# A change to a kernel

A Trainium2 kernel in raw Bass. Each change is traced through the code before it is run; then its result is given, and at the end why.

## The inputs

From the reference program:

~~~python
kernel_name = 'mk_xattn_ffn_d1_seqx_r8_ae4e09'
~~~

The reference program's inputs, by name, type and shape:

~~~text
x: float32 [8, 128, 128]
ctx_1024: float32 [8, 128, 128]
L0_xattn_wq: float32 [128, 128]
L0_xattn_bq: float32 [128]
L0_xattn_wk: float32 [128, 128]
L0_xattn_bk: float32 [128]
L0_xattn_wv: float32 [128, 128]
L0_xattn_bv: float32 [128]
L0_xattn_wo: float32 [128, 128]
L0_xattn_bo: float32 [128]
L0_ffn_norm_scale: float32 [128]
L0_ffn_gate_w: float32 [32, 128]
L0_ffn_gate_b: float32 [32]
L0_ffn_w1: float32 [32, 256, 128]
L0_ffn_b1: float32 [32, 256]
L0_ffn_w2: float32 [32, 128, 128]
L0_ffn_b2: float32 [32, 128]
~~~

## The kernel

This version passes the check below. Parts that the changes do not touch are left out, as marked.

~~~python
from contextlib import ExitStack
import numpy as np
import concourse.bass as bass
from concourse import mybir
F32 = mybir.dt.float32
BF16 = mybir.dt.bfloat16
I32 = mybir.dt.int32
U32 = mybir.dt.uint32
ALU = mybir.AluOpType
ACT = mybir.ActivationFunctionType
AX = mybir.AxisListType
P = 128
B = 8
D = 128
# ... lines 15 to 19 left out
K = 4
FF = 128
TOK = B * P
C = 64
UNITS = 64
# ... lines 25 to 30 left out
PE_ROWS = (1, 3, 5, 7)
# ... lines 32 to 35 left out
PARTS = ((0, 1), (1, 4), (4, 8))
ROW = D + 4
LIMIT = 7.0
ROUND = 3.0 * 2.0 ** 22
ALPHA = 1.702
EPS = 1e-5
C_ID, C_TRI, C_IOTA, C_BASE, C_CODE, C_P, C_DUMMY = 0, 128, 256, 288, 320, 352, 353
C_PAIR = C_DUMMY + TILES
C_NEXT, C_HALF, C_PART, C_MASK = C_PAIR + 1, C_PAIR + 2, C_PAIR + 3, C_PAIR + 4
C_BQ, C_BK, C_BV, C_END = C_MASK + 4, C_MASK + 8, C_MASK + 9, C_MASK + 11
# ... lines 46 to 51 stand in the diff
def fetched(q):
    return 32 * (q // U + 1) - (16 if q % U == 0 else 0)
def shape_constants(bq, bk, bv):
    c = np.zeros((P, C_END), np.float32)
    p = np.arange(P)
    c[:, C_ID:C_ID + P] = np.eye(P)
    c[:, C_TRI:C_TRI + P] = p[:, None] < p[None, :]
    c[:, C_IOTA:C_IOTA + E] = np.arange(E)
    c[:, C_BASE:C_BASE + E] = TOK * np.arange(E)
    b, k = np.meshgrid(np.arange(B), np.arange(K), indexing="ij")
    c[:, C_CODE:C_CODE + B * K] = (b * P * K + k).reshape(-1)[None, :] + K * p[:, None]
    c[:, C_P] = p
    c[:, C_DUMMY:C_DUMMY + TILES] = K * TOK + C * E + P * np.arange(TILES)[None, :] + p[:, None]
# ... lines 65 to 68 left out
    c[:, C_MASK:C_MASK + GH] = p[:, None] // DK % GH == np.arange(GH)[None, :]
    c[p, C_BQ + p // DK % GH] = bq
    c[:, C_BK] = bk
    c[:, C_BV] = bv
    c[:, C_BQF] = bq
    return c
def blank_rows():
    r = np.zeros((C, E, ROW), np.float32)
    r[:, :, D] = K * TOK + C * np.arange(E)[None, :] + np.arange(C)[:, None]
    return r
def build(nc, x, ctxT, wqkvT, woT, bo, scale, gateT, gate_b, w12T, b12, blank, consts, out):
# ... lines 80 to 84 left out
    with ctx:
# ... lines 86 to 92 left out
        wo_sb = sb("wo_sb", [P, D])
        bo_sb = sb("bo_sb", [P, D])
# ... lines 95 to 98 left out
        cst = sb("cst", [P, C_END])
# ... lines 100 to 106 left out
        tri_bf = sb("tri_bf", [P, P], BF16)
# ... lines 108 to 110 left out
        bo_full = sb("bo_full", [P, D])
# ... lines 112 to 121 left out
        qm = sb("qm", [P, B, GH, P])
# ... lines 123 to 128 left out
        mT_sb = sb("mT_sb", [P, P], BF16)
# ... lines 130 to 163 left out
        ones_e = sb("ones_e", [UNITS, E])
# ... lines 165 to 194 left out
        bank = [scores[0][:, 0:512], scores[0][:, 512:1024], scores[1][:, 0:512], scores[1][:, 512:1024]]
        bank += [ctx.enter_context(nc.psum_tensor(f"bank{i}", [P, 512], F32))[:, :] for i in range(4, 8)]
        mT_ps = [bank[4][:, 0:P], bank[6][:, 0:P]]
# ... lines 198 to 200 left out
        tT_ps = bank[5][:, 2 * P:3 * P]
        g_ps = bank[5][:, 3 * P:3 * P + E]
        rank_ps = bank[6][:, 2 * P:2 * P + E]
        bo_ps = bank[5][:, 0:P]
# ... lines 205 to 207 left out
        qa_mm = sem("qa_mm")
        qb_mm = sem("qb_mm")
        kT_mm = sem("kT_mm")
        v_mm = sem("v_mm")
        qa_done = sem("qa_done")
        qb_done = sem("qb_done")
        kT_done = sem("kT_done")
        max_done = [sem("max_done0"), sem("max_done1")]
        split_done = [sem("split_done0"), sem("split_done1")]
        bo_mm = sem("bo_mm")
        bo_done = sem("bo_done")
        mT_mm = [sem("mT_mm0"), sem("mT_mm1")]
        mT_done = [sem("mT_done0"), sem("mT_done1")]
        rows_done = sem("rows_done")
        wqkv_ld = sem("wqkv_ld")
        ln_ld = sem("ln_ld")
        wo_ld = sem("wo_ld")
# ... lines 225 to 227 left out
        const_set = sem("const_set")
        pool_set = sem("pool_set")
# ... lines 230 to 242 left out
        yT_done = sem("yT_done")
        v_done = sem("v_done")
        x_ld = [sem(f"x_ld{i}") for i in range(3)]
        c_ld = [sem(f"c_ld{i}") for i in range(3)]
        s_mm = [sem("s_mm0"), sem("s_mm1")]
        st_mm = [sem("st_mm0"), sem("st_mm1")]
        exp_done = [sem("exp_done0"), sem("exp_done1")]
        pv_mm = sem("pv_mm")
        oT_done = sem("oT_done")
# ... lines 252 to 255 left out
        onT_done = sem("onT_done")
        wo_mm = sem("wo_mm")
        x2_done = sem("x2_done")
# ... lines 259 to 267 left out
        g_done = sem("g_done")
# ... lines 269 to 274 left out
        plhot_done = sem("plhot_done")
# ... lines 276 to 331 left out
        def load_kept(engine, b):
            src = returned[0:K * TOK, :].rearrange("(b p k) d -> b p k d", k=K, p=P)
# ... lines 334 to 402 left out
        def _(pool):
            pool.memset(half_neg[:, :], -0.5).then_inc(pool_set, 1)
            pool.memset(v_ext[:, :, :, :], 0.0).then_inc(pool_set, 1)
            pool.memset(mx[:, :, :], 0.0).then_inc(pool_set, 1)
            pool.memset(rows[:, :, :, D:ROW], 0.0).then_inc(pool_set, 1)
            pool.memset(bias_tab[:, :], 0.0).then_inc(btab_set, 1)
            pool.memset(aside[:, :], 0.0).then_inc(btab_set, 1)
            pool.wait_ge(pool_set, 4)
            pool.memset(v_ext[:, :, :, DK:DK + 1], 1.0).then_inc(pool_set, 1)
            def root_one(i):
                lo, hi = PARTS[i]
                pool.wait_ge(ve1_done, i + 1)
                pool.tensor_tensor(rs1[:, lo:hi], ve1[:, lo:hi], half_neg[:, 0:hi - lo], ALU.pow).then_inc(rs1_done, 1)
            def add_bo(lo, hi):
                pool.wait_ge(bo_done, 1)
                for b in range(lo, hi):
                    pool.tensor_tensor(xbo[:, b, :], x_sb[:, b, :], bo_full[:, :], ALU.add).then_inc(xbo_done, 1)
# ... lines 420 to 424 left out
            pool.tensor_scalar(m_sum[:, :], cst[:, C_BASE:C_BASE + E], 1.0 / P, None, ALU.mult).then_inc(msum_done, 1)
            pool.tensor_scalar(less_base[:, :], cst[:, C_BASE:C_BASE + E], -1.0 / P, None, ALU.mult).then_inc(msum_done, 1)
            pool.tensor_scalar(oh_first[:, :], cst[:, C_IOTA:C_IOTA + E], cst[:, C_PART:C_PART + 1], None,
                               ALU.is_equal).then_inc(btab_set, 1)
            for i in range(3):
                pool.wait_ge(x_ld[i], 16)
# ... lines 431 to 438 left out
            def split_again():
                pool.wait_ge(s_mm[0], 4)
                pool.wait_ge(btab_part, 2)
                pool.wait_ge(bres_done, 1)
                pool.tensor_tensor(b_res[0:E, 1, :], b_res[0:E, 0, :], bias_tab[0:E, :], ALU.subtract).then_inc(bres_done, 1)
            def scatter(r, ks):
                pool.wait_ge(rows_done, r + 1)
                pool.wait_ge(pos_done, r + 1)
                pool.wait_ge(filled, 16)
                pool.wait_ge(code_set, 1)
                pool.sem_inc(pool_turn, 1)
                for k in ks:
                    pool.indirect_dma_start(
                        out=routed, out_offset=bass.IndirectOffsetOnAxis(ap=pos[:, r, k:k + 1], axis=0),
                        in_=rows[:, r, k, :], in_offset=None).then_inc(sent[r % SLOTS], 16)
            def root(c):
                if c >= 1:
                    pool.wait_ge(rows_done, c)
                    pool.wait_ge(g_done, c)
                if c < B - 2:
                    pool.wait_ge(mv2_done, c + 1)
                    pool.tensor_scalar(ve2[:, :], mv2[:, 1:2], 1.0 + EPS, EPS * EPS, ALU.mult,
                                       ALU.add).then_inc(ve2_done, 1)
                pool.wait_ge(ve2_done, c + 1)
                pool.tensor_tensor(rs2[:, :], ve2[:, :], half_neg[:, 0:1], ALU.pow).then_inc(rs2_done, 1)
# ... lines 464 to 480 stand in the diff
            root(B - 1)
            scatter(B - 2, range(K))
            scatter(B - 1, range(K))
            pool.wait_ge(ve3_done, 1)
            pool.tensor_tensor(rs3[:, :], ve3[:, :], half_neg[:, :], ALU.pow).then_inc(rs3_done, 1)
            for i, tiles in enumerate(ITEMS):
                pool.wait_ge(ysb_done, i + 1)
                pool.wait_ge(code_done, i + 1)
                pool.sem_inc(pool_turn, 1)
# ... lines 490 to 494 left out
        def _(act):
            act.dma_start(wqkv_sb[:, :], wqkvT).then_inc(wqkv_ld, 16)
            act.dma_start(cst[:, :], consts).then_inc(cst_ld, 16)
            ctx_rows = ctxT.rearrange("i (b t) -> i b t", b=B)
            act.dma_start(cT_all[:, 1:4, :], ctx_rows[:, 1:4]).then_inc(c_ld[1], 16)
            act.dma_start(bo_sb[:, :], bo.to_broadcast([P, D])).then_inc(ln_ld, 16)
            act.dma_start(sc_sb[:, :], scale.to_broadcast([P, D])).then_inc(ln_ld, 16)
            act.dma_start(gb_sb[:, :], gate_b.to_broadcast([P, E])).then_inc(ln_ld, 16)
            def copy(dst, src):
                return act.activation(dst, src, ACT.Copy)
            def by_row(src):
                return src.rearrange("p (b s) -> p b s", s=P)
            def take_y(i, src):
# ... lines 508 to 518 stand in the diff
                act.activation(kT_sb[:, lo:hi, :], by_row(src), ACT.Identity,
                               bias=cst[:, C_BK:C_BK + 1]).then_inc(kT_done, 1)
            def take_v(r):
                act.wait_ge(v_mm, max(r + 1, 2))
                copy(v_ext[:, r % 2, :, 0:DK], v_ps[:, r % 2, :].rearrange("p (h d) -> p h d", h=H)).then_inc(v_done, 1)
            def round_bias(i):
                n = (3 - i) * E
                if i == 0:
                    act.wait_ge(bias_ld, 16)
                    act.wait_ge(btab_set, 1)
                else:
                    act.wait_ge(bres_done, i)
                src = b_res[0:n, i - 1, :] if i else b_sb[:, :]
                copy(bias_tab[0:n, :], src).then_inc(btab_part, 1)
            def exp_half(half, r):
                act.wait_ge(st_mm[half], r + 1)
                act.activation(pT[:, half, :, :, :], scores[half][:, :].rearrange("p (j i s) -> p j i s", j=2, i=HP // 2),
                               ACT.Exp, scale=float(DK) ** -0.5).then_inc(exp_done[half], 1)
            take_y(0, bank[0][:, 0:P])
            act.wait_ge(cst_ld, 16)
            take_k(0, bank[4][:, 0:P])
            def take_x2(c):
                act.wait_ge(tmp_done, c + 1)
                copy(x2[:, c, :], wo_ps).then_inc(x2_done, 1)
            def write_rows(c):
                act.wait_ge(rs2_done, c + 1)
                act.activation(rows[:, c, :, 0:D], tmp[:, None, :].to_broadcast([P, K, D]), ACT.Copy,
                               scale=rs2[:, 0:1]).then_inc(rows_done, 1)
            def take_on(c):
                act.wait_ge(onT_mm, c + 1)
                copy(onT[:, :], onT_ps).then_inc(onT_done, 1)
            def take_o(b):
                act.wait_ge(pv_mm, b + 1)
                copy(oT[:, :, :], bank[7]).then_inc(oT_done, 1)
# ... lines 553 to 599 stand in the diff
            take_t(B - 2, tT_late)
            take_x2(B - 2)
            write_rows(B - 2)
            take_on(B - 1)
            take_t(B - 1, tT_late)
            take_x2(B - 1)
            write_rows(B - 1)
            act.wait_ge(wsub_done, 1)
            act.activation(ew[:, :, :], ew[:, :, :], ACT.Exp).then_inc(ew_done, 1)
            act.activation(table_ahead[:, :], half_neg[:, 0:1], ACT.Sigmoid)
            for i in range(SLOTS):
                act.wait_ge(sent[i], 16 * K * len(range(i, B, SLOTS)))
            load_starts(act, 0)
            load_starts(act, 1)
            def take_rows(i):
                act.wait_ge(xtT_mm, i + 1)
                n = len(ITEMS[i])
                copy(xtT[:, i % 2, 0:n, :], bank[4 + i % 2][:, 0:n * P].rearrange("p (h s) -> p h s", h=n)).then_inc(xtT_done, 1)
            def pstep(i):
# ... lines 619 to 621 left out
                if i >= 1:
                    for h in range(len(ITEMS[i - 1])):
                        act.wait_ge(hidT_mm, BEFORE[i - 1] + h + 1)
                        copy(hidT[:, 1 - par, h, :], bank[6 + h][:, 0:P]).then_inc(hidT_done, 1)
                if START <= i < len(ITEMS) - 1:
                    take_rows(i + 1)
                if i < len(ITEMS):
                    n = len(ITEMS[i])
                    act.wait_ge(glu_done, i + 1)
                    act.activation(sg[:, par, 0:n, :], glu[:, par, 0:n, :], ACT.Sigmoid, scale=ALPHA).then_inc(sg_done, 1)
# ... lines 632 to 642 left out
            def spread_weights(j):
                if j == 0:
                    act.wait_ge(w_done, 1)
                for m in (2 * j, 2 * j + 1):
                    r, k = m // K, m % K
                    act.activation(diag_w[:, r, k, :], ident, ACT.Copy,
                                   scale=w_all[:, PE_ROWS[r], k:k + 1]).then_inc(diag_w_done, 1)
# ... lines 650 to 663 left out
            for i, b in enumerate(PE_ROWS):
                act.wait_ge(weighed_mm, i + 1)
                copy(acc[:, b, :], bank[i][:, 0:D]).then_inc(acc_done[b], K)
                store_out(act, b)
        @block.tensor
        def _(pe):
            def busy(k, b=7):
                for _ in range(k):
                    pe.matmul(bank[b], ones_bf[:, :], ones_bf[:, None, :].to_broadcast([P, 4, P]), start=True, stop=True)
            pe.wait_ge(const_set, 1)
            busy(9)
            def turn_y(i, dst):
                lo, hi = PARTS[i]
                pe.wait_ge(y_done, hi)
                for b in range(lo, hi):
                    ins = pe.transpose(dst[:, (b - lo) * P:(b - lo + 1) * P], y_all[:, b, :], ident)
                ins.then_inc(yT_mm, 1)
            def project_k(i, dst):
# ... lines 682 to 689 stand in the diff
                pe.matmul(v_ps[:, r % 2, :], cT_all[:, r, :], wqkv_sb[:, 2 * D:3 * D], start=True, stop=True).then_inc(v_mm, 1)
            def group(g):
                return slice(32 * g, 32 * g + 32)
            def plain(g, r, j):
                return pe.matmul(bank[g][:, j * P:(j + 1) * P], qm[group(g), r, j, :], kT_sb[group(g), r, :],
                                 start=True, stop=True)
            def products(g, r):
                pe.matmul(bank[g], kT_sb[group(g), r, :], qm[group(g), r, :, :], start=True, stop=False)
# ... lines 698 to 703 stand in the diff
                    for g in other:
                        products(g, row_shifted)
                if row_plain is not None:
                    for j in range(GH):
                        for g in mine:
# ... lines 709 to 719 stand in the diff
                        ins = pe.matmul(bank[7][32 * j:32 * j + 32, (2 * half + g) * P:(2 * half + g + 1) * P],
                                        v_ext[:, par, GH * (2 * half + g) + j, :], pT[:, half, g, j, :], start=True, stop=True)
                return ins
            def turn_max(half, r):
                pe.wait_ge(split_done[half], r + 1)
                if r == 0:
                    pe.matmul(mT_ps[half][64 * half:64 * half + 64, :], mx[:, 2 * half:2 * half + 2, :], id_bf[:, :],
                              start=True, stop=True).then_inc(mT_mm[half], 1)
                else:
                    pe.matmul(mT_ps[half], mx[:, :, :], id_bf[:, :], start=True, stop=True).then_inc(mT_mm[half], 1)
            def turn_on(c):
                pe.wait_ge(on_done, c + 1)
                pe.transpose(onT_ps, on[:, :], ident).then_inc(onT_mm, 1)
            def project_o(c):
                pe.wait_ge(xbo_done, c + 1)
                pe.matmul(wo_ps, ident, xbo[:, c, :], start=True, stop=False)
                pe.wait_ge(onT_done, c + 1)
                pe.matmul(wo_ps, onT[:, :], wo_sb[:, :], start=False, stop=True).then_inc(wo_mm, 1)
            def rank(e):
                pe.wait_ge(m_done, e + 1)
                pe.wait_ge(msum_done, min(e, SUMMED) + 2)
                pe.matmul(rank_ps, tri_bf[:, :], counts_of(e), start=True, stop=False)
                for late in range(SUMMED, e):
                    pe.matmul(rank_ps, ones_bf[:, :], counts_of(late), start=False, stop=False)
                pe.matmul(rank_ps, ones_bf[:, :], m_sum[:, :], start=False, stop=True).then_inc(rank_mm, 1)
            def turn_o(b):
                pe.wait_ge(oT_done, b + 1)
                for g in range(G):
                    ins = pe.transpose(bank[4][:, g * P:(g + 1) * P], oT[:, g, :], ident)
                ins.then_inc(o_mm, 1)
            def turn_t(c, dst):
                pe.wait_ge(tmp_done, c + 1)
                pe.transpose(dst, tmp[:, :], ident).then_inc(tT_mm, 1)
            def gate(c, dst):
                pe.wait_ge(tT_done, c + 1)
                pe.matmul(dst, tT[:, :], gate_sb[:, :], start=True, stop=True).then_inc(gate_mm, 1)
            pe.wait_ge(wqkv_ld, 16)
            project_k(0, bank[4][:, 0:P])
# ... lines 758 to 843 stand in the diff
            pe.wait_ge(g_done, B - 2)
            project_o(B - 2)
            pe.wait_ge(oT_done, B - 1)
            weigh_values(0, (B - 1) % 2)
            pe.wait_ge(exp_done[1], B)
            weigh_values(1, (B - 1) % 2).then_inc(pv_mm, 1)
            turn_t(B - 2, tT_late)
            busy(1, 3)
            turn_o(B - 1)
            gate(B - 2, g_late)
            busy(2, 3)
            pe.wait_ge(plhot_done, B - 2)
            turn_on(B - 1)
            pe.wait_ge(x2_done, B - 1)
            busy(2, 3)
            project_o(B - 1)
            rank(B - 2)
            busy(3, 3)
            turn_t(B - 1, tT_late)
            busy(2, 3)
            pe.wait_ge(g_done, B - 1)
            gate(B - 1, g_late)
            busy(5, 3)
            pe.wait_ge(plhot_done, B - 1)
            rank(B - 1)
# ... lines 869 to 875 left out
            pe.wait_ge(plhot_done, B)
# ... lines 877 to 890 left out
            def bias(dst, t, cols, opens=True):
# ... lines 892 to 980 left out
        def _(dve):
            dve.memset(ones_bf[:, :], 1.0).then_inc(const_set, 1)
            dve.memset(ones_f[:, :], 1.0).then_inc(const_set, 1)
            def stats(lo, hi):
                for b in range(lo, hi):
                    dve.bn_stats(st1[:, b, :], x_sb[:, b, :]).then_inc(st1_done, 1)
            def variance(lo, hi):
                for b in range(lo, hi):
                    dve.wait_ge(st1_done, b + 1)
                    dve.bn_aggr(mv1[:, b, :], st1[:, b, :]).then_inc(mv1_done, 1)
                dve.wait_ge(mv1_done, hi)
                dve.tensor_scalar(ve1[:, lo:hi], mv1[:, lo:hi, 1], EPS, None, ALU.add).then_inc(ve1_done, 1)
            def normalise(i):
                dve.wait_ge(rs1_done, i + 1)
                for b in range(*PARTS[i]):
                    dve.tensor_scalar(y_all[:, b, :], x_sb[:, b, :], mv1[:, b, 0:1], rs1[:, b:b + 1],
                                      ALU.subtract, ALU.mult).then_inc(y_done, 1)
            def take_q(r, src, js):
                shape = [P, js.stop - js.start, P]
                dve.scalar_tensor_tensor(out=qm[:, r, js, :], in0=src[:, None, :].to_broadcast(shape),
                                         scalar=cst[:, C_BQF:C_BQF + 1],
                                         in1=cst[:, C_MASK + js.start:C_MASK + js.stop, None].to_broadcast(shape),
                                         op0=ALU.add, op1=ALU.mult).then_inc(qb_done, 1)
# ... lines 1004 to 1013 left out
            dve.wait_ge(x_ld[1], 16)
            stats(1, 4)
            variance(1, 4)
            def row_max(half, r):
                mine = slice(2 * half, 2 * half + 2)
                dve.wait_ge(s_mm[half], r + 1)
                if r >= 1:
                    dve.wait_ge(mT_mm[half], r)
                dve.tensor_reduce(mx_words[:, mine, 0:GH], scores[half][:, :].rearrange("p (g j t) -> p g j t", g=2, j=GH),
                                  AX.X, ALU.max).then_inc(max_done[half], 1)
                dve.wait_ge(max_done[half], r + 1)
                dve.tensor_tensor(mx_parts[:, mine, 0:GH, 0], mx_words[:, mine, 0:GH], mx_parts[:, mine, 0:GH, 1],
                                  ALU.subtract).then_inc(split_done[half], 1)
            def row_counts(e):
                dve.wait_ge(hot_done, e + 1)
                if e <= SUMMED:
                    dve.wait_ge(msum_done, e + 2)
                with nc.allow_low_precision(reason="sums of at most four zeros and ones are exact"):
                    dve.tensor_reduce(counts_of(e), hot[:, :, :].rearrange("p k e -> p e k"), AX.X,
                                      ALU.add).then_inc(m_done, 1)
            def row_stats(c):
                dve.wait_ge(wo_mm, c + 1)
                dve.bn_stats(st2[:, :], wo_ps).then_inc(st2_done, 1)
                dve.wait_ge(st2_done, c + 1)
                if c >= 1:
                    dve.wait_ge(ve2_done, c)
                dve.bn_aggr(mv2[:, :], st2[:, :]).then_inc(mv2_done, 1)
                if c >= B - 2:
                    dve.wait_ge(mv2_done, c + 1)
                    dve.wait_ge(rs2_done, c)
                    dve.tensor_scalar(ve2[:, :], mv2[:, 1:2], 1.0 + EPS, EPS * EPS, ALU.mult, ALU.add).then_inc(ve2_done, 1)
            def row_scaled(c):
                dve.wait_ge(mv2_done, c + 1)
                if c >= 1:
                    dve.wait_ge(tT_mm, c)
                    dve.wait_ge(rows_done, c)
                dve.scalar_tensor_tensor(out=tmp[:, :], in0=wo_ps, scalar=mv2[:, 0:1],
                                         in1=sc_sb[:, :], op0=ALU.subtract, op1=ALU.mult).then_inc(tmp_done, 1)
            def row_places(e):
                dve.wait_ge(rank_mm, e + 1)
                dve.tensor_tensor(pl_hot[:, :, :], hot[:, :, :], rank_ps[:, None, :].to_broadcast([P, K, E]),
                                  ALU.mult).then_inc(plhot_done, 1)
                dve.wait_ge(plhot_done, e + 1)
                with nc.allow_low_precision(reason="row numbers below 2**15 are exact"):
                    dve.tensor_reduce(pos[:, e, :], pl_hot[:, :, :], AX.X, ALU.add).then_inc(pos_done, 1)
            def row_values(b):
                o16 = bank[4].rearrange("p (h d) -> p h d", h=H)
                dve.wait_ge(o_mm, b + 1)
                dve.reciprocal(rden[:, :, :], o16[:, :, DK:DK + 1]).then_inc(rden_done, 1)
                dve.wait_ge(rden_done, b + 1)
                if b >= 1:
                    dve.wait_ge(onT_mm, b)
                dve.tensor_tensor(on[:, :].rearrange("p (h d) -> p h d", h=H), o16[:, :, 0:DK],
                                  rden[:, :, :].to_broadcast([P, H, DK]), ALU.mult).then_inc(on_done, 1)
            def row_choice(c, src):
                dve.wait_ge(gate_mm, c + 1)
                dve.wait_ge(rs2_done, c + 1)
                dve.scalar_tensor_tensor(out=g_sb[:, :], in0=src, scalar=rs2[:, 0:1], in1=gb_sb[:, :],
                                         op0=ALU.mult, op1=ALU.add).then_inc(g_done, 1)
                dve.wait_ge(g_done, c + 1)
                dve.sem_inc(dve_turn, 1)
                dve.max(top[:, c, :], g_sb[:, :]).then_inc(top_done, 1)
                dve.wait_ge(top_done, c + 1)
                dve.max_index(topi[:, :], top[:, c, :], g_sb[:, :]).then_inc(topi_done, 1)
                dve.wait_ge(topi_done, c + 1)
# ... lines 1079 to 1121 stand in the diff
            row_values(B - 1)
            row_choice(B - 2, g_late)
            row_counts(B - 2)
            row_stats(B - 1)
            row_scaled(B - 1)
            row_places(B - 2)
            row_choice(B - 1, g_late)
            row_counts(B - 1)
            row_places(B - 1)
            dve.tensor_tensor(ew[:, :, :], top[:, :, 0:K], top[:, :, 0:1].to_broadcast([P, B, K]),
                              ALU.subtract).then_inc(wsub_done, 1)
            dve.wait_ge(cnt_mm, 1)
            dve.tensor_scalar(share[:, :], bank[7][0:UNITS, 0:E], 1.0 / C, 0.5 / C - 0.5 - 1.0 / C, ALU.mult,
                              ALU.add).then_inc(plan_step, 1)
            dve.tensor_copy(cnt[:, :], bank[7][0:UNITS, 0:E]).then_inc(plan_step, 1)
            dve.wait_ge(plan_step, 2)
            dve.tensor_scalar(whole[:, :], share[:, :], ROUND, None, ALU.add).then_inc(plan_step, 1)
            dve.wait_ge(plan_step, 3)
            dve.tensor_scalar(nt[:, :], whole[:, :], -ROUND, 0.0, ALU.add, ALU.max).then_inc(plan_step, 1)
            dve.wait_ge(plan_step, 4)
            dve.tensor_tensor_scan(incl[:, :], ones_e[:, :], nt[:, :], 0.0, ALU.mult, ALU.add).then_inc(plan_step, 1)
            dve.wait_ge(plan_step, 5)
            dve.tensor_tensor(excl[:, :], incl[:, :], nt[:, :], ALU.subtract).then_inc(plan_step, 1)
            dve.tensor_scalar(past[:, :], incl[:, :], cst[0:UNITS, C_P:C_P + 1], None, ALU.is_le).then_inc(plan_step, 1)
            dve.wait_ge(plan_step, 7)
            dve.tensor_reduce(ecol[:, :], past[:, :], AX.X, ALU.add).then_inc(plan_step, 1)
# ... lines 1148 to 1153 left out
            dve.tensor_tensor_reduce(out=junk[:, 0, :], in0=e_hot[:, :], in1=excl[:, :], scale=1.0, scalar=0.0,
                                     op0=ALU.mult, op1=ALU.add, accum_out=base_i[:, :]).then_inc(plan_step, 1)
            dve.tensor_tensor_reduce(out=junk[:, 1, :], in0=e_hot[:, :], in1=cnt[:, :], scale=1.0, scalar=0.0,
                                     op0=ALU.mult, op1=ALU.add, accum_out=cnt_i[:, :]).then_inc(plan_step, 1)
# ... lines 1158 to 1160 left out
            dve.tensor_scalar(m_i[:, :], cnt_i[:, :], -float(C), 0.0, ALU.add, ALU.max).then_inc(plan_step, 1)
# ... lines 1162 to 1164 left out
            dve.scalar_tensor_tensor(out=plan[:, 1:2], in0=plan[:, 0:1], scalar=float(TOK), in1=r0_i[:, :],
                                     op0=ALU.mult, op1=ALU.add).then_inc(plan_step, 1)
# ... lines 1167 to 1169 left out
            dve.tensor_tensor(diag[:, :, :], cst[0:UNITS, None, C_ID:C_ID + UNITS].to_broadcast([UNITS, 4, UNITS]),
                              plan[:, :, None].to_broadcast([UNITS, 4, UNITS]), ALU.mult).then_inc(diag_done, 1)
# ... lines 1172 to 1182 left out
            for part, units in ((slice(0, C), slice(0, TILES)), (slice(C, P), slice(TILES, UNITS))):
                low, high = (bank[6][part, a * UNITS:(a + 1) * UNITS][:, units] for a in (2, 3))
                n = units.stop - units.start
                dve.tensor_scalar(inv[part, 0, 0:n], low, cst[part, C_HALF:C_HALF + 1], None, ALU.is_gt).then_inc(inv_done, 1)
# ... lines 1187 to 1273 left out
~~~

## The check

Each version is built for the chip and then run in the instruction-level simulator with its race detector on. The run must end, and the outputs must be finite and agree with the reference within bounds. A version can fail by a data race, a semaphore race, a deadlock, NaN or inf, wrong values, a read of memory that it has not written, or a refusal by the build. The simulator fills memory that was never written with NaN and refuses most reads of bytes that still belong to an earlier tile. The race detector takes semaphore waits and drains, with what follows from them, as order. Queue order serves between TensorE's matmuls and transposes, except in the row-tile case below; on another engine it does not order a compute instruction's write after an earlier compute instruction's read, whatever the distance. It also counts as data races, when nothing orders them, two engines on one PSUM bank and 32-partition quadrant, reads included; two matmuls from different row tiles of one tiling mode into one bank and quadrant; and two Pool instructions in which different Q7 cores both read or both write the same 16 partitions, the cores being counted from each operand's start partition. A wait on an engine's compute instruction covers its earlier compute instructions. Most reads of SBUF or PSUM bytes last written under another tensor's name are refused, padding included.

## Change 1, to the kernel above

~~~diff
--- before.py
+++ after.py
@@ -46,6 +46,7 @@
 C_BQF = C_MASK + 10
 GH = H // G
 SLOTS = 3
+FRONT = 4
 SUMMED = B - 3
 def sent_back(i):
     return 16 * sum(len(ITEMS[j]) for j in range(i % U, i + 1, U))
@@ -464,17 +465,17 @@
             def add_counts(r):
                 pool.wait_ge(rank_mm, r + 1)
                 pool.tensor_tensor(m_sum[:, :], m_sum[:, :], counts_of(r), ALU.add).then_inc(msum_done, 1)
-            for s in range(B):
+            root(0)
+            split_again()
+            root(1)
+            add_counts(0)
+            scatter(0, range(K))
+            for s in range(FRONT, B):
                 c, e = s - 2, s - 3
-                if e >= 0:
-                    add_counts(e)
-                    scatter(e, (0,))
-                if c >= 0:
-                    root(c)
-                if s == 2:
-                    split_again()
-                if e >= 0:
-                    scatter(e, (1, 2, 3))
+                add_counts(e)
+                scatter(e, (0,))
+                root(c)
+                scatter(e, (1, 2, 3))
             scatter(B - 3, (0,))
             root(B - 2)
             scatter(B - 3, (1, 2, 3))
@@ -508,11 +509,14 @@
                 lo, hi = PARTS[i]
                 act.wait_ge(yT_mm, i + 1)
                 copy(yT_all[:, lo:hi, :], by_row(src)).then_inc(yT_done, 1)
-            def take_q(src):
+            def take_q(j, src):
                 act.wait_ge(qa_mm, 1)
-                for j in range(GH // 2):
-                    act.activation(qm[:, 4:8, j, :], by_row(src), ACT.Identity, bias=cst[:, C_BQ + j:C_BQ + j + 1],
-                                   scale=cst[:, C_MASK + j:C_MASK + j + 1]).then_inc(qa_done, 1)
+                act.activation(qm[:, 4:8, j, :], by_row(src), ACT.Identity, bias=cst[:, C_BQ + j:C_BQ + j + 1],
+                               scale=cst[:, C_MASK + j:C_MASK + j + 1]).then_inc(qa_done, 1)
+            def take_max(half, r):
+                act.wait_ge(mT_mm[half], r + 1)
+                part = slice(64 * half, 64 * half + 64)
+                copy(mT_sb[part, :], mT_ps[half][part, :]).then_inc(mT_done[half], 1)
             def take_k(i, src):
                 lo, hi = PARTS[i]
                 act.wait_ge(kT_mm, i + 1)
@@ -553,47 +557,63 @@
             def take_t(c, src):
                 act.wait_ge(tT_mm, c + 1)
                 copy(tT[:, :], src).then_inc(tT_done, 1)
-            for s in range(B):
+            def front():
+                take_k(1, bank[6][:, P:4 * P])
+                take_k(2, bank[7])
+                take_max(0, 0)
+                take_y(1, bank[5][:, 0:3 * P])
+                exp_half(0, 0)
+                take_max(1, 0)
+                act.wait_ge(pool_set, 5)
+                take_v(0)
+                take_v(1)
+                round_bias(0)
+                exp_half(1, 0)
+                take_max(0, 1)
+                take_o(0)
+                exp_half(0, 1)
+                take_max(1, 1)
+                take_v(2)
+                exp_half(1, 1)
+                take_on(0)
+                take_y(2, bank[5])
+                take_max(0, 2)
+                take_q(0, bank[5])
+                take_o(1)
+                take_q(1, bank[5])
+                exp_half(0, 2)
+                take_max(1, 2)
+                take_v(3)
+                round_bias(1)
+                exp_half(1, 2)
+                take_on(1)
+                take_max(0, 3)
+                take_o(2)
+                take_x2(0)
+                exp_half(0, 3)
+                take_t(0, tT_ps)
+                take_max(1, 3)
+                write_rows(0)
+                take_v(4)
+                take_x2(1)
+                take_t(1, tT_ps)
+                write_rows(1)
+            front()
+            for s in range(FRONT, B):
                 a, b, c = s, s - 1, s - 2
-                if s == 0:
-                    take_y(1, bank[5][:, 0:3 * P])
-                if c >= 0:
-                    take_on(c)
-                if b >= 0:
-                    exp_half(1, b)
-                act.wait_ge(mT_mm[0], a + 1)
-                copy(mT_sb[0:64, :], mT_ps[0][0:64, :]).then_inc(mT_done[0], 1)
-                if s == 0:
-                    take_k(1, bank[6][:, P:4 * P])
-                    act.wait_ge(pool_set, 5)
-                    take_v(0)
-                    take_v(1)
-                if b >= 0:
-                    take_o(b)
-                if c >= 1:
-                    take_x2(c)
+                take_on(c)
+                exp_half(1, b)
+                take_max(0, a)
+                take_o(b)
+                take_x2(c)
                 exp_half(0, a)
-                if s == 1:
-                    take_y(2, bank[5])
-                if c >= 1:
-                    take_t(c, tT_ps)
-                act.wait_ge(mT_mm[1], a + 1)
-                copy(mT_sb[64:128, :], mT_ps[1][64:128, :]).then_inc(mT_done[1], 1)
-                if s == 0:
-                    take_k(2, bank[7])
-                    round_bias(0)
-                if c >= 1:
-                    write_rows(c)
-                if 1 <= a < B - 1:
+                take_t(c, tT_ps)
+                take_max(1, a)
+                write_rows(c)
+                if a < B - 1:
                     take_v(a + 1)
-                if s == 1:
-                    take_q(bank[5])
-                if c == 0:
-                    take_x2(c)
-                    take_t(c, tT_ps)
-                    write_rows(c)
-                if s in (2, 4):
-                    round_bias(s // 2)
+                if s == 4:
+                    round_bias(2)
             take_on(B - 2)
             exp_half(1, B - 1)
             take_o(B - 1)
@@ -682,8 +702,7 @@
                 lo, hi = PARTS[i]
                 pe.wait_ge(c_ld[i], 16)
                 pe.matmul(dst, wqkv_sb[:, D:2 * D], cT_all[:, lo:hi, :], start=True, stop=True).then_inc(kT_mm, 1)
-            def project_q(i, dst):
-                lo, hi = PARTS[i]
+            def project_q(i, lo, hi, dst):
                 pe.wait_ge(yT_done, i + 1)
                 return pe.matmul(dst, wqkv_sb[:, 0:D], yT_all[:, lo:hi, :], start=True, stop=True)
             def project_v(r):
@@ -698,6 +717,12 @@
             def shift(g, j):
                 return pe.matmul(bank[g][:, j * P:(j + 1) * P], sel[group(g), j, :], mT_sb[group(g), :],
                                  start=False, stop=j == GH - 1)
+            def shifts(half, r):
+                pe.wait_ge(mT_done[half], r + 1)
+                for j in range(GH):
+                    for g in (2 * half, 2 * half + 1):
+                        last = shift(g, j)
+                last.then_inc(st_mm[half], 1)
             def scores_block(half, row_plain, row_shifted):
                 mine, other = (2 * half, 2 * half + 1), (2 - 2 * half, 3 - 2 * half)
                 if row_shifted is not None:
@@ -709,11 +734,7 @@
                             last = plain(g, row_plain, j)
                     last.then_inc(s_mm[half], 1)
                 if row_shifted is not None:
-                    pe.wait_ge(mT_done[1 - half], row_shifted + 1)
-                    for j in range(GH):
-                        for g in other:
-                            last = shift(g, j)
-                    last.then_inc(st_mm[1 - half], 1)
+                    shifts(1 - half, row_shifted)
             def weigh_values(half, par):
                 for g in range(2):
                     for j in range(GH):
@@ -758,86 +779,113 @@
             pe.wait_ge(cst_ld, 16)
             turn_y(0, bank[0])
             busy(1)
-            project_q(0, bank[2][:, 0:P]).then_inc(qb_mm, 1)
+            project_q(0, 0, 1, bank[2][:, 0:P]).then_inc(qb_mm, 1)
             busy(2)
-            for s in range(B):
+            def front():
+                pe.wait_ge(kT_done, 1)
+                pe.wait_ge(qb_done, 1)
+                scores_block(0, 0, None)
+                scores_block(1, 0, None)
+                project_k(1, bank[6][:, P:4 * P])
+                project_k(2, bank[7])
+                pe.wait_ge(const_set, 4)
+                turn_max(0, 0)
+                for g in (0, 1):
+                    products(g, 0)
+                turn_y(1, bank[5])
+                shifts(0, 0)
+                project_q(1, 1, 2, bank[5][:, 0:P]).then_inc(qb_mm, 1)
+                project_q(1, 2, 4, bank[5][:, P:3 * P]).then_inc(qb_mm, 1)
+                pe.wait_ge(kT_done, 3)
+                turn_max(1, 0)
+                project_v(0)
+                project_v(1)
+                pe.wait_ge(qb_done, 2)
+                pe.wait_ge(exp_done[0], 1)
+                scores_block(0, 1, 0)
+                pe.wait_ge(v_done, 2)
+                weigh_values(0, 0)
+                turn_max(0, 1)
+                pe.wait_ge(exp_done[1], 1)
+                weigh_values(1, 0).then_inc(pv_mm, 1)
+                scores_block(1, 1, 1)
+                pe.wait_ge(qb_done, 4)
+                pe.wait_ge(wo_ld, 32)
+                pe.matmul(bo_ps, cst[:, C_BV:C_BV + 1].to_broadcast([P, P]), wo_sb[:, :],
+                          start=True, stop=True).then_inc(bo_mm, 1)
+                turn_o(0)
+                project_v(2)
+                turn_max(1, 1)
+                pe.wait_ge(exp_done[0], 2)
+                scores_block(0, 2, 1)
+                turn_on(0)
+                pe.wait_ge(bo_done, 1)
+                turn_y(2, bank[5])
+                pe.wait_ge(oT_done, 1)
+                pe.wait_ge(v_done, 3)
+                weigh_values(0, 1)
+                pe.wait_ge(onT_done, 1)
+                turn_max(0, 2)
+                project_q(2, 4, 8, bank[5]).then_inc(qa_mm, 1)
+                pe.wait_ge(exp_done[1], 2)
+                weigh_values(1, 1).then_inc(pv_mm, 1)
+                scores_block(1, 2, 2)
+                turn_o(1)
+                project_v(3)
+                turn_max(1, 2)
+                pe.wait_ge(exp_done[0], 3)
+                scores_block(0, 3, 2)
+                pe.wait_ge(oT_done, 2)
+                pe.wait_ge(v_done, 4)
+                weigh_values(0, 0)
+                pe.wait_ge(qa_done, 2)
+                pe.wait_ge(qb_done, 8)
+                project_o(0)
+                turn_on(1)
+                pe.wait_ge(onT_done, 2)
+                turn_max(0, 3)
+                pe.wait_ge(exp_done[1], 3)
+                weigh_values(1, 0).then_inc(pv_mm, 1)
+                scores_block(1, 3, 3)
+                pe.wait_ge(x2_done, 1)
+                turn_t(0, tT_ps)
+                turn_o(2)
+                project_v(4)
+                turn_max(1, 3)
+                gate(0, g_ps)
+                pe.wait_ge(g_done, 1)
+                project_o(1)
+                pe.wait_ge(const_set, 5)
+                pe.wait_ge(mT_done[1], 4)
+                rank(0)
+                pe.wait_ge(x2_done, 2)
+                turn_t(1, tT_ps)
+                gate(1, g_ps)
+                turn_on(2)
+            front()
+            for s in range(FRONT, B):
                 a, b, c, e = s, s - 1, s - 2, s - 3
-                if s == 0:
-                    pe.wait_ge(kT_done, 1)
-                    pe.wait_ge(qb_done, 1)
-                if s == 1:
-                    pe.wait_ge(kT_done, 2)
-                    pe.wait_ge(qb_done, 4)
-                if s == 4:
-                    pe.wait_ge(qa_done, 2)
-                    pe.wait_ge(qb_done, 8)
-                if b >= 0:
-                    pe.wait_ge(exp_done[0], b + 1)
-                scores_block(0, a, b if b >= 0 else None)
-                if e >= 0:
-                    rank(e)
-                if s == 0:
-                    scores_block(1, 0, None)
-                    turn_y(1, bank[5])
-                    project_k(1, bank[6][:, P:4 * P])
-                    project_v(0)
-                    project_v(1)
-                    pe.wait_ge(const_set, 4)
-                    turn_max(0, 0)
-                    project_q(1, bank[5][:, 0:3 * P]).then_inc(qb_mm, 1)
-                if s == 1:
-                    pe.wait_ge(const_set, 5)
-                    pe.wait_ge(wo_ld, 32)
-                    pe.matmul(bo_ps, cst[:, C_BV:C_BV + 1].to_broadcast([P, P]), wo_sb[:, :],
-                              start=True, stop=True).then_inc(bo_mm, 1)
-                    pe.wait_ge(kT_done, 3)
-                if b >= 0:
-                    if b >= 1:
-                        pe.wait_ge(oT_done, b)
-                    pe.wait_ge(v_done, b + 2 if b + 2 < B else B)
-                    weigh_values(0, b % 2)
-                if c >= 0:
-                    if c >= 1:
-                        pe.wait_ge(g_done, c)
-                        project_o(c)
-                if c == 0:
-                    pe.wait_ge(onT_done, 1)
-                if s >= 1:
-                    turn_max(0, a)
-                if b >= 0:
-                    pe.wait_ge(exp_done[1], b + 1)
-                    weigh_values(1, b % 2).then_inc(pv_mm, 1)
-                scores_block(1, a if s else None, a)
-                if s == 0:
-                    pe.wait_ge(kT_done, 2)
-                    turn_max(1, 0)
-                    pe.wait_ge(v_done, 2)
-                    project_k(2, bank[7])
-                else:
-                    if s == 1:
-                        pe.wait_ge(bo_done, 1)
-                        turn_y(2, bank[5])
-                    if c == 0:
-                        pe.wait_ge(qa_done, 2)
-                        pe.wait_ge(qb_done, 8)
-                        project_o(0)
-                    turn_o(b)
-                    if a < B - 1:
-                        project_v(a + 1)
-                    if c >= 1:
-                        pe.wait_ge(x2_done, c + 1)
-                        turn_t(c, tT_ps)
-                    if e >= 0:
-                        pe.wait_ge(plhot_done, e + 1)
-                    turn_max(1, a)
-                    if s == 1:
-                        project_q(2, bank[5]).then_inc(qa_mm, 1)
-                    if c == 0:
-                        pe.wait_ge(x2_done, 1)
-                        turn_t(c, tT_ps)
-                    if c >= 0:
-                        gate(c, g_ps)
-                    turn_on(b)
+                pe.wait_ge(exp_done[0], b + 1)
+                scores_block(0, a, b)
+                rank(e)
+                pe.wait_ge(oT_done, b)
+                pe.wait_ge(v_done, b + 2 if b + 2 < B else B)
+                weigh_values(0, b % 2)
+                pe.wait_ge(g_done, c)
+                project_o(c)
+                turn_max(0, a)
+                pe.wait_ge(exp_done[1], b + 1)
+                weigh_values(1, b % 2).then_inc(pv_mm, 1)
+                scores_block(1, a, a)
+                turn_o(b)
+                if a < B - 1:
+                    project_v(a + 1)
+                pe.wait_ge(x2_done, c + 1)
+                turn_t(c, tT_ps)
+                pe.wait_ge(plhot_done, e + 1)
+                turn_max(1, a)
+                gate(c, g_ps)
+                turn_on(b)
             scores_block(0, None, B - 1)
             pe.wait_ge(onT_done, B - 1)
             rank(B - 3)
@@ -1079,43 +1127,55 @@
                 dve.tensor_tensor(hot[:, :, :], cst[:, None, C_IOTA:C_IOTA + E].to_broadcast([P, K, E]),
                                   topi[:, 0:K, None].to_broadcast([P, K, E]), ALU.is_equal).then_inc(hot_done, 1)
             dve.wait_ge(pool_set, 4)
-            for s in range(B):
+            def front():
+                row_max(0, 0)
+                normalise(1)
+                row_max(1, 0)
+                for r in (1, 2):
+                    dve.wait_ge(qb_mm, r + 1)
+                    take_q(r, bank[5][:, (r - 1) * P:r * P], slice(0, GH))
+                row_max(0, 1)
+                take_q(3, bank[5][:, 2 * P:3 * P], slice(0, GH))
+                dve.wait_ge(x_ld[2], 16)
+                stats(4, 8)
+                variance(4, 8)
+                row_max(1, 1)
+                dve.wait_ge(bo_mm, 1)
+                dve.wait_ge(ln_ld, 48)
+                dve.tensor_tensor(bo_full[:, :], bo_ps, bo_sb[:, :], ALU.add).then_inc(bo_done, 1)
+                row_values(0)
+                normalise(2)
+                row_max(0, 2)
+                dve.tensor_copy(tri_bf[:, :], cst[:, C_TRI:C_TRI + P]).then_inc(const_set, 1)
+                dve.memset(ones_e[:, :], 1.0).then_inc(const_set, 1)
+                row_max(1, 2)
+                row_values(1)
+                dve.wait_ge(qa_done, 2)
+                for r in range(4, 8):
+                    take_q(r, bank[5][:, (r - 4) * P:(r - 3) * P], slice(GH // 2, GH))
+                row_max(0, 3)
+                row_stats(0)
+                row_scaled(0)
+                row_max(1, 3)
+                row_choice(0, g_ps)
+                row_counts(0)
+                row_values(2)
+                row_stats(1)
+                row_scaled(1)
+                row_places(0)
+                row_choice(1, g_ps)
+                row_counts(1)
+            front()
+            for s in range(FRONT, B):
                 a, b, c, e = s, s - 1, s - 2, s - 3
                 row_max(0, a)
-                if s == 0:
-                    normalise(1)
-                if s == 1:
-                    dve.wait_ge(bo_mm, 1)
-                    dve.wait_ge(ln_ld, 48)
-                    dve.tensor_tensor(bo_full[:, :], bo_ps, bo_sb[:, :], ALU.add).then_inc(bo_done, 1)
-                    normalise(2)
-                if s == 2:
-                    dve.wait_ge(qa_done, 2)
-                    for r in range(4, 8):
-                        take_q(r, bank[5][:, (r - 4) * P:(r - 3) * P], slice(GH // 2, GH))
-                if e >= 0:
-                    row_places(e)
-                if c >= 1:
-                    row_stats(c)
-                    row_scaled(c)
+                row_places(e)
+                row_stats(c)
+                row_scaled(c)
                 row_max(1, a)
-                if c == 0:
-                    row_stats(c)
-                    row_scaled(c)
-                if s == 0:
-                    dve.wait_ge(qb_mm, 2)
-                    for r in range(1, 4):
-                        take_q(r, bank[5][:, (r - 1) * P:r * P], slice(0, GH))
-                    dve.wait_ge(x_ld[2], 16)
-                    stats(4, 8)
-                    variance(4, 8)
-                    dve.tensor_copy(tri_bf[:, :], cst[:, C_TRI:C_TRI + P]).then_inc(const_set, 1)
-                    dve.memset(ones_e[:, :], 1.0).then_inc(const_set, 1)
-                if b >= 0:
-                    row_values(b)
-                if c >= 0:
-                    row_choice(c, g_ps)
-                    row_counts(c)
+                row_values(b)
+                row_choice(c, g_ps)
+                row_counts(c)
             row_places(B - 3)
             row_stats(B - 2)
             row_scaled(B - 2)
~~~

### Trace

1. The hunks, in order.
   - Constants: `FRONT = 4` is added.
   - Pool: turns 0 to 3 are unrolled as `root(0)`, `split_again()`, `root(1)`, `add_counts(0)`, `scatter(0)`. The loop then runs s = 4..7.
   - ACT: `take_q` takes one j, and a new `take_max` copies half of `mT_ps`. A `front()` replaces turns 0..3 and touches banks 4 to 7, scores, `qm`, `pT` and `oT`.
   - PE helpers: `project_q` gets explicit `lo, hi`, and `shifts` is factored out.
   - PE `front()`: `project_k(1)` and `project_k(2)` move earlier. The middle query projection splits into two matmuls on bank 5, each with an increment of `qb_mm`.
   - DVE `front()`: `take_q(1)`, `take_q(2)` and `take_q(3)` are spread out with waits `qb_mm >= r + 1`. The tri and ones writes move later.

2. PE opening. `scores_block(0, 0, None)` needs `kT_done` 1 and `qb_done` 1. ACT's `take_k(0)` gives the first. The DVE step for row 0 lies in left-out lines. `s_mm[0]` = 1 and `s_mm[1]` = 1 follow. `project_k(1)` writes bank 6 and `project_k(2)` writes bank 7, giving `kT_mm` 2 and 3. ACT's first two steps, `take_k(1)` and `take_k(2)`, wait for exactly those values.

3. May `products(0, 0)` overwrite bank 0 while DVE reads the row maxima? `turn_max(0, 0)` first waits `split_done[0]` >= 1. That comes from the DVE tensor_tensor issued behind a wait on `max_done[0]` >= 1, so the reduce has finished. This is ordered.

4. Bank 5 before the projections. `turn_y(1, bank[5])` waits `y_done` 4, which `normalise(1)` supplies after `row_max(0, 0)`. ACT's `take_y(1)` waits `yT_mm` 2, reads columns 0:3P and raises `yT_done` to 2. Both new `project_q(1, ...)` calls wait `yT_done` >= 2, so ACT's read of bank 5 is over before either matmul.

5. `qb_mm` values. `project_q(0, 0, 1, bank[2][:, 0:P])` makes 1. `project_q(1, 1, 2, bank[5][:, 0:P])` makes 2. `project_q(1, 2, 4, bank[5][:, P:3 * P])` makes 3. The shapes agree: one row gives P columns and two rows give 2P.

6. DVE takes `for r in (1, 2)`: `dve.wait_ge(qb_mm, r + 1)`, then `take_q(r, bank[5][:, (r - 1) * P:r * P], ...)`.
   - For r = 1 the wait is for 2, met when the first bank 5 matmul ends.
   - The instruction then reads `bank[5][:, 0:P]` on all 128 partitions.
   - Does anything hold the second matmul, which writes `bank[5][:, P:3 * P]`, away from that read? The columns differ, but all 512 fp32 columns are one 2 KiB bank, and both accesses cover all four quadrants.

7. Orders in one direction: the second matmul before the read. That would need a DVE wait for `qb_mm` >= 3 or a later PE increment. DVE's earlier waits in `front()` are `s_mm[0]` 1, `rs1_done` 2 and `s_mm[1]` 1. Both score increments come from PE blocks issued before either projection. None covers the matmul.

8. Orders in the other direction: the read before the second matmul. Its only wait is `yT_done` >= 2. PE's first wait on that read is `pe.wait_ge(qb_done, 2)`, after `turn_max(1, 0)` and both `project_v` calls, hence behind the second matmul. Nothing orders the pair. The PSUM page of the Trainium skill says that a TensorE write and a VectorE read on one bank and quadrant at once raise a collision even at disjoint columns.

9. The removed code is a useful comparison: one matmul wrote 0:3P with `qb_mm` 2, and DVE waited for 2 before any of rows 1..3. The split loses that cover for r = 1. For r = 2 the wait is 3, which covers both matmuls. `take_q(3)` has no wait of its own but follows the wait for 3 on the same queue, and it reads 2P:3P.

10. Does a hang come before this? `kT_done` 3 needs ACT steps one and two. `turn_max(1, 0)` needs `row_max(1, 0)`, placed before the `qb_mm` waits on DVE. `qb_done` 2 needs `take_q(1)`. `exp_done[0]` 1 needs `st_mm[0]` 1, from `shifts(0, 0)`, which needs `mT_done[0]` 1 from `take_max(0, 0)`, before `take_y(1)`. No cycle stands here.

11. Later front. `scores_block(0, 1, 0)` needs `mT_done[1]` 1 inside its shifts, and ACT's `take_max(1, 0)` comes right after `exp_half(0, 0)`. The bias matmul on bank 5 waits `qb_done` 4, so all takes are over. `turn_y(2, bank[5])` waits `bo_done` 1. `project_q(2, 4, 8)` waits `yT_done` 3, after ACT's `take_y(2)`.

12. The ACT and DVE reads of the last projection are kept apart. DVE waits `qa_done` 2 after ACT's two `take_q(j, ...)`, each adding one. PE's next bank 5 write, `turn_t(0, tT_ps)`, or `project_o(0)` if the left-out `wo_ps` lies in bank 5, follows waits for `qa_done` 2 and `qb_done` 8.

13. Pool. `root(0)` waits `mv2_done` 1, from DVE `row_stats(0)` after `project_o(0)`. `split_again` needs `s_mm[0]` 4, `btab_part` 2 and `bres_done` 1. PE's `scores_block(0, 3, 2)` and ACT's `round_bias(1)` are both issued before `project_o(1)`. `root(1)` needs `rows_done` 1 and `g_done` 1, neither of which waits on it. `add_counts(0)` waits `rank_mm` 1, and PE's `rank(0)` needs `m_done` 1 from `row_counts(0)`. No hang is seen.

14. `tri_bf` moves later, but `rank(0)` sits behind `const_set` 5. The `rank_ps` write in bank 6 sits behind `mT_done[1]` 4, so ACT's read of that bank has ended. `v_ps`, `wo_ps` and `onT_ps` are defined in left-out lines, so their banks are not judged.

15. Weighing. The pair of step 8 is unordered on every schedule, early in `front()`, and uses only printed lines. No deadlock or illegal operand is found ahead of it. The forecast is a data race on PSUM bank 5 between the second middle `project_q` and DVE's `take_q(1)`.

Verdict before the run: it fails with a data race (chance of passing: 5 in 100).

### Result

The version failed with a data race.

~~~text
PsumBankConflict: PSUM bank conflict (core 0): DVE READ(bank5) and the earlier PE WRITE(bank5) both use PSUM bank 5, partitions 0-31, and nothing orders them: the earlier instruction is PE instruction #49 and engine DVE is only synchronized with PE instructions through #48.
Prior Instruction I-1763 :  PE Matmult wait:S[yT_done]>=2 out=[dt.float32@bank5_set+128:[[512, 128], [1, 256]]] in=[dt.float32@yT_all_set+256:[[1024, 128], [1, 256]], dt.float32@wqkv_sb_set:[[384, 128], [1, 128]]] start_tensor_calc=True stop_tensor_calc=True tile_size=(128, 128) tile_position=(0, 0)  update:S[qb_mm]++1
Current Instruction I-4037 : DVE TensorScalarPtr wait:S[qb_mm]>=2 out=[dt.float32@qm_set+512:[[4096, 128], [1, 512]]] in=[dt.float32@bank5_set:[[512, 128], [0, 4], [1, 128]], dt.float32@cst_set+415:[[416, 128], [1, 1]], dt.float32@cst_set+405:[[416, 128], [1, 4], [0, 128]]] op0=AluOpType.add reverse0=False op1=AluOpType.mult reverse1=False apply_transpose=False is_tensor_scalar_addr=False is_scalar_tensor_tensor=True is_tensor_tensor_scan=False negate_second_output=False  update:S[qb_done]++1
~~~

## Trying a fix

Step 8 found this fault. The prior PE write, `bank5_set+128`, 256 wide, is the second middle `project_q`, instruction #49. The current DVE read is `take_q(1)`, whose wait `qb_mm` >= 2 reaches only #48. It has to wait for 3.

~~~diff
--- before.py
+++ after.py
@@ -1133,5 +1133,5 @@
                 row_max(1, 0)
                 for r in (1, 2):
-                    dve.wait_ge(qb_mm, r + 1)
+                    dve.wait_ge(qb_mm, 3)
                     take_q(r, bank[5][:, (r - 1) * P:r * P], slice(0, GH))
                 row_max(0, 1)
~~~

Waiting for `qb_mm` 3 puts both matmuls before all three DVE takes, and the next bank 5 write already waits for `qb_done` 4. Neither matmul needs a DVE take, so no cycle arises. The printed front waits for banks 4, 6 and 7 also trace through. The remaining risk is a second fault hidden behind the first, most likely through the left-out banks of `onT_ps`, `wo_ps` or `v_ps`. Chance of passing: 85 in 100.

The patched version passed the check.

The run bears out the diagnosis of step 8: the only changed line makes DVE wait for the second matmul, which orders the unordered pair. The patched version was not run on a chip. The patch cures the fault. `take_q(1)` can no longer run beside the second matmul, but that overlap on one bank was the fault itself. With the patch all three takes wait for both matmuls, as they waited for the single matmul before the change. A `qb_done` >= 2 wait on PE between the matmuls would also serve. "Neither matmul needs a DVE take" is false: both follow `pe.wait_ge(qb_done, 1)`. They need none of the three later takes.

## Why change 1 failed

The deciding rule is the one the trace takes from the PSUM page of the Trainium skill: two engines may not use one bank and quadrant at once, disjoint columns included. Before the change one matmul covered all three rows, so DVE's wait left no PE write of that group outstanding.

A chip is exposed too: the skill page reports `PSUM_COLLISION` and mostly wrong read data for TensorE writes against VectorE reads, even at disjoint columns, if they overlap in time. No chip run was made.

The trace in hindsight. The forecast was right. Steps 6 to 8 decided it, and the message confirms both instructions and the missing order. Step 9 correctly names the old protection. Step 1 is wrong in one detail: `take_q(3)` has no `qb_mm` wait of its own, as step 9 says, and `qb_mm` never reaches 4. Step 7's list of DVE's earlier waits omits the `max_done` waits inside `row_max`, which are on DVE's own instructions and cover no PE matmul. Neither slip affects the forecast. The claim in step 12, "PE's next bank 5 write, `turn_t(0, tT_ps)`", rests on left-out lines, since the banks of `v_ps`, `wo_ps` and `onT_ps` are not printed. The no-hang findings of steps 10 and 13, where the printed waits were followed, agree with the pass of the patched version, which changes only DVE's `qb_mm` wait.

To carry over. When one PSUM matmul is split into several with separate semaphore increments, check that a reader released by an early increment does not use the bank and quadrant that a later matmul of the split writes, even at other columns, unless a wait orders the two in one direction or the other.
